# A change to a kernel

A Trainium2 kernel in Tile for eight cores. Each change is traced through the code before it is run; then its result is given, and at the end why.

## The inputs

From the reference program:

~~~python
kernel_name = 'mk_seq_preln_d1_jaxref_r8_27af44'
~~~

The reference program's inputs, by name, type and shape, before any split over the cores:

~~~text
L0_attn_x: bfloat16 [8, 256, 128]
L0_attn_W_xproj: bfloat16 [96, 128]
L0_attn_W_dt: bfloat16 [128, 64]
L0_attn_b_dt: bfloat16 [128]
L0_attn_A_log: bfloat16 [128, 16]
L0_attn_D: bfloat16 [128]
L0_ffn_router_weight: bfloat16 [8, 128]
L0_ffn_ff_pre_act_weight: bfloat16 [8, 512, 128]
L0_ffn_gate_weight: bfloat16 [8, 512, 128]
L0_ffn_ff_post_act_weight: bfloat16 [8, 128, 512]
~~~

## The kernel

This version passes the check below.

~~~python
import math
from contextlib import ExitStack
import ml_dtypes
import numpy as np
import concourse.bass as bass
from concourse import mybir
from concourse.kernels.custom_comms.mesh import tile_mesh_allgather_device
BF = mybir.dt.bfloat16
F32 = mybir.dt.float32
U32 = mybir.dt.uint32
ACT = mybir.ActivationFunctionType
ALU = mybir.AluOpType
AX = mybir.AxisListType
E = mybir.EngineType
GROUPS = [list(range(8))]
CAP, EPS = 640, 1.1920929e-07
DIAG = (False, False)
BANKS = {"ra": 2, "rb": 2, "po": 2}
ORDER = """
selx2:V selx1:P bn_0:V selx3:P ag_0:V lnv_0:S selx0:P ~12 Tw:PE exv_0:S xn_0:V expA:S bn_1:V wdtTc:S ~2 Tx_0:PE
selA3:V selA1:P wc:PE xT_0:S wcc:S bdf:V ag_1:V selA0:V ~2 z_0:PE lnv_1:S selA2:P wT0:PE exv_1:S za_0:S wBC:V xn_1:V
bc_0:PE ze_0:S mine0:V wT1:PE zl_0:S zm_0:V snd0:P bcc_0:S wT2:PE dl_0:V mine1:S Tx_1:PE dgD:P dx_0:V pd01:PE xT_1:S
Tr:PE px01:PE snd1:P mine2:S rwT:V px02:PE bt01:V ex01:S xi0:PE pd00:PE snd2:P z_1:PE cp02:S pd02:PE sc01:V px00:PE
za_1:S bc_1:PE ex02:S cp00:S bt02:V hc01:P zm_1:V bcc_1:S ~7 px03:PE bt00:V ze_1:S ex00:S sc02:V zl_1:S ~4 y01:PE
pd03:PE cp03:S ex03:S dl_1:V hc02:P bt03:V ~4 pd13:PE cy1:S cy2:S dx_1:V pd12:PE sc03:V ex13:S px13:PE px12:PE ex12:S
y02:PE pd10:PE sc00:V cp12:S pd11:PE hc03:P cp13:S ex11:S ~4 px10:PE bt12:V hc00:P y03:PE cy0:S bt13:V px11:PE ex10:S
sc12:V cp11:S cp10:S ~5 y00:PE bs0:V cy3:S hc12:P bt10:V ag0:V sc13:V r00:S r10:S tbl:S h20:V hc13:P bt11:V ~19
Th0:PE sc10:V hT0:S ~4 p01:PE g03:PE pc01:S p05:PE sc11:V hc10:P g00:PE si03:S lm0:PE p04:PE si00:S g07:PE lg0:V
x2c0:V pc04:S mx0:V hc11:V xi1:PE y12:PE y13:PE mi0:V si07:S dd0:V y10:PE y11:PE xf0:V g06:PE eb0:V ea0:P bs1:V
pc05:S g01:PE ag1:V th0:S r01:P si06:S p07:PE tp0:V tm0:V r11:P p06:PE tr0:V si01:S te0:V g04:PE m06:V es0:P pc07:S
g02:PE m01:P zs0:V si04:S h21:V p00:PE ua0:V p02:PE da0:V si02:S ub0:V Th1:PE m00:V o06:PE m04:P hT1:S g05:PE x2c1:S
g17:PE db0:V m02:V si05:S p12:PE lm1:PE m07:P si17:S rc0:V lg1:V ~1 g13:PE kw0:V mx1:V p14:PE pc12:S c06:V g16:PE
mi1:V dd1:V o02:PE xf1:V si13:S m05:P eb1:V o00:PE c02:V th1:S p16:PE si16:S tm1:V g12:PE c00:V o07:PE pc14:S tr1:V
ea1:P m16:V g10:PE tp1:P si12:S cn:PE p10:PE te1:P c07:V es1:P p13:PE cnc:S ua1:V si10:S zs1:V g14:PE csd:P m12:P
ub1:V m13:V o04:PE pc10:S g15:PE o05:PE c04:S da1:V db1:V p15:PE si15:S m10:P rc1:V c05:V a04:PE o16:PE si14:S kw1:V
p17:PE m15:V o01:PE c16:S g11:PE pc17:S m14:P c01:V o10:PE a16:PE si11:S o13:PE c10:V p03:PE c13:V o12:PE m17:P m03:V
p11:PE c12:S o14:PE m11:V a12:PE o15:PE c14:S o03:PE c15:S a14:PE o17:PE c03:V a15:PE fin0:V o11:PE c17:S send0:P
a17:PE c11:V fin1:V cs:V send1:P cm:V cf:V
"""
def input_shard_spec():
    s = ("core_a", "core_b", "hbm")
    return {
        "L0_attn_x": (s, None, None),
        "L0_ffn_ff_pre_act_weight": (s, None, None),
        "L0_ffn_gate_weight": (s, None, None),
        "L0_ffn_ff_post_act_weight": (s, None, None),
    }
def kernel(tc, ins, outs):
    nc = tc.nc
    bf = lambda a: np.ascontiguousarray(np.asarray(a).astype(ml_dtypes.bfloat16))
    p = np.arange(128)
    sely_d = nc.inline_tensor(bf((p // 16)[:, None] == np.arange(8)[None, :]), "c_sely")
    toks_d = nc.inline_tensor(np.arange(2048, dtype=np.float32), "c_toks")
    x, out = ins["L0_attn_x"], outs[0]
    V, S, P, T = nc.vector, nc.scalar, nc.gpsimd, nc.tensor
    with ExitStack() as st:
        cst = st.enter_context(tc.sbuf_pool(name="cst", bufs=1))
        wk = st.enter_context(tc.sbuf_pool(name="wk", bufs=3))
        ps = st.enter_context(tc.psum_pool(name="ps", bufs=1))
        sb = lambda shape, dt, name: cst.tile(shape, dt, name=name)
        bank = lambda tag, shape=(128, 512), dt=F32, bufs=2: ps.tile(list(shape), dt, tag=tag, name=tag, bufs=bufs)
        S.preload_act_table_set("natural_log_exp_and_others")
        x_sb = sb([128, 2, 128], BF, "x_sb")
        ident = sb([128, 128], BF, "ident")
        sely = sb([128, 8], BF, "sely")
        sel = sb([128, 2048], BF, "sel")
        wx = sb([96, 128], BF, "wx")
        wdt = sb([128, 64], BF, "wdt")
        alog = sb([128, 16], BF, "alog")
        bdt = sb([128, 1], BF, "bdt")
        dcol = sb([128, 1], BF, "dcol")
        rw = sb([8, 128], BF, "rw")
        wraw = [sb([128, 4, 128], BF, f"wraw{q}") for q in range(3)]
        mine = [sb([128, 512], BF, f"mine{q}") for q in range(3)]
        wall = [sb([128, 8, 512], BF, f"wall{q}") for q in range(3)]
        outb = [sb([128, 128], BF, f"outb{j}") for j in range(2)]
        oall = [sb([32, 8, 4, 128], BF, f"oall{j}") for j in range(2)]
        SP = nc.sync
        xv = x[0].rearrange("(j p) d -> j p d", p=128)
        SP.dma_start(x_sb[:, 0, :], xv[0])
        S.dma_start(wdt[:], ins["L0_attn_W_dt"][:, :])
        SP.dma_start(wx[:], ins["L0_attn_W_xproj"][:, :])
        S.dma_start(x_sb[:, 1, :], xv[1])
        SP.dma_start(alog[:], ins["L0_attn_A_log"][:, :])
        S.dma_start(bdt[:], ins["L0_attn_b_dt"][:].rearrange("(p o) -> p o", o=1))
        w1, wg, w2 = (ins["L0_ffn_ff_pre_act_weight"], ins["L0_ffn_gate_weight"], ins["L0_ffn_ff_post_act_weight"])
        SP.dma_start(wraw[0][:], wg[0].rearrange("(c p) h -> p c h", p=128))
        SP.dma_start(wraw[1][:], w1[0].rearrange("(c p) h -> p c h", p=128))
        SP.dma_start(wraw[2][:].rearrange("p a b -> p (a b)"), w2[0])
        SP.dma_start(sely[:], sely_d[:, :])
        SP.dma_start(dcol[:], ins["L0_attn_D"][:].rearrange("(p o) -> p o", o=1))
        SP.dma_start(rw[:], ins["L0_ffn_router_weight"][:, :])
        mytok = sb([128, 2], F32, "mytok")
        SP.dma_start(mytok[:], toks_d[bass.ds(SP.partition_id() * 256, 256)].rearrange("(j p) -> p j", p=128))
        ones = sb([128, 1], BF, "ones")
        cnt = sb([1, 32], F32, "cnt")
        pick = sb([128, 2, 2, 8], BF, "pick")
        call = sb([1, 8, 32], F32, "call")
        csum = sb([1, 8], F32, "csum")
        cmax = sb([1, 1], F32, "cmax")
        over = sb([1, 1], mybir.dt.int32, "over")
        cs = st.enter_context(ExitStack())
        cc = cs.enter_context(tc.collective(replica_groups=GROUPS, shared_outs=[t[:] for t in wall + oall + [call]], sems=4))
        cs.enter_context(tc.manual_schedule(engines={E.DVE, E.Activation, E.Pool, E.PE, E.SP}))
        P.memset(ones[:], 1.0)
        junk = sb([128, 256], BF, "junk")
        V.memset(junk[:], 0.0)
        idf = sb([128, 128], F32, "idf")
        P.iota(idf[:], [[1, 128]], base=0, channel_multiplier=-1, allow_small_or_imprecise_dtypes=True)
        iot = sb([128, 8], F32, "iot")
        P.iota(iot[:], [[1, 8]], base=0, channel_multiplier=0, allow_small_or_imprecise_dtypes=True)
        epst = sb([128, 1], F32, "epst")
        V.memset(epst[:], 1e-5)
        mhalf = sb([128, 1], F32, "mhalf")
        V.memset(mhalf[:], -0.5)
        dA = [[sb([128, 4, 128 + 2 * j], F32, f"dA{j}_{u}") for u in range(4)] for j in range(2)]
        bt = [[sb([128, 4, 128 + 2 * j], BF, f"bt{j}_{u}") for u in range(4)] for j in range(2)]
        for u in range(4):
            V.memset(dA[0][u][:, :, 0:1], 0.0)
            V.memset(dA[1][u][:, :, 0:2], 0.0)
            V.memset(bt[1][u][:, :, 0:1], 0.0)
        V.tensor_scalar(ident[:], idf[:], 0.0, None, ALU.is_equal)
        xln = sb([128, 2, 128], BF, "xln")
        xlnT = sb([128, 256], BF, "xlnT")
        xs = [xlnT[:, 0:128], xlnT[:, 128:256]]
        rstd = [sb([128, 1], F32, f"rstd{j}") for j in range(2)]
        mv = [sb([128, 2], F32, f"mv{j}") for j in range(2)]
        wdtT = sb([64, 128], BF, "wdtT")
        wBC = sb([128, 2, 8, 16], BF, "wBC")
        wcomb = sb([128, 128], BF, "wcomb")
        expA = sb([128, 16], BF, "expA")
        bdf = sb([128, 1], F32, "bdf")
        selA = [sb([128, 32, 16], BF, f"selA{u}") for u in range(4)]
        delta = [sb([128, 128], BF, f"delta{j}") for j in range(2)]
        dx = [sb([128, 128], BF, f"dx{j}") for j in range(2)]
        bc8 = [sb([128, 2, 128], BF, f"bc8{j}") for j in range(2)]
        zc = [sb([128, 128], F32, f"zc{j}") for j in range(2)]
        zr = [sb([128, 128], F32, f"zr{j}") for j in range(2)]
        rwT = sb([128, 8], BF, "rwT")
        diagD = sb([128, 128], BF, "diagD")
        dxr = [[sb([128, 4, 128], BF, f"dxr{j}_{u}") for u in range(4)] for j in range(2)]
        py = [bank(f"py{j}", bufs=1) for j in range(2)]
        fl = lambda t: t[:].rearrange("p a b -> p (a b)")
        v4 = lambda t: t[:].rearrange("p (a b) -> p a b", a=4)
        hs = [[sb([128, 4, 128 + 2 * j], BF, f"h{j}_{u}") for u in range(4)] for j in range(2)]
        hcs = [[sb([128, 4, 128], BF, f"hc{j}_{u}") for u in range(4)] for j in range(2)]
        x2 = [sb([128, 128], F32, f"x2{j}") for j in range(2)]
        h2 = [sb([128, 128], BF, f"h2{j}") for j in range(2)]
        h2T = [sb([128, 128], BF, f"h2T{j}") for j in range(2)]
        kw8 = [sb([128, 8], F32, f"kw8{j}") for j in range(2)]
        acc = [sb([128, 128], F32, f"acc{j}") for j in range(2)]
        diag = [sb([128, 1024], BF, f"diag{j}") if DIAG[j] else None for j in range(2)]
        h2k = [sb([128, 1024], BF, f"h2k{j}") if DIAG[j] else None for j in range(2)]
        bcast = lambda j, k: bc8[j][:, k, :].unsqueeze(1).broadcast_to([128, 4, 128])
        small = (("b1", 6), ("bst", 6), ("mv", 2), ("rs", 1), ("lg", 8), ("m8", 8), ("ixf", 2), ("dl", 8), ("th", 8), ("ta", 8), ("tb", 8), ("ex", 8),
                 ("zs", 1), ("es", 1), ("den", 1), ("t1", 8))
        L = [{n: sb([128, k], F32, f"{n}{j}") for n, k in small} for j in range(2)]
        for j in range(2):
            L[j].update({f"eq{k}": pick[:, j, k, :] for k in range(2)})
        ix = [sb([128, 8], U32, f"ix{j}") for j in range(2)]
        eng = {"V": V, "S": S, "P": P}
        cpy = lambda e, o, i: S.copy(o, i) if e == "S" else eng[e].tensor_copy(o, i)
        pt = {}
        ops = {}
        op = lambda name, fn, alloc=None: ops.__setitem__(name, (fn, alloc))
        wide = ((128, 1024), BF)
        def t_small(b):
            T.transpose(b[:64, :128], wdt[:], ident[:])
            T.transpose(b[:, 128:224], wx[:], ident[:96, :96])
        op("Tw", t_small, ("ra", *wide))
        op("wdtTc", lambda e: cpy(e, wdtT[:], pt["Tw"][:64, :128]))
        op("wc", lambda b: T.matmul(b[:, :128], wx[0:64, :], wdtT[:], start=True, stop=True), ("po",))
        op("wcc", lambda e: cpy(e, wcomb[:], pt["wc"][:, :128]))
        op("wBC", lambda e: cpy(e, wBC[:], pt["Tw"][:, 192:224].rearrange("p (k n) -> p k n", k=2).unsqueeze(2).broadcast_to([128, 2, 8, 16])))
        op("expA", lambda e: S.activation(expA[:], alog[:], ACT.Exp))
        op("bdf", lambda e: cpy(e, bdf[:], bdt[:]))
        for u in range(4):
            op(f"selx{u}", lambda e, u=u: cpy(e, sel[:, u * 512 : (u + 1) * 512].rearrange("p (a b) -> p a b", b=16),
                                              ident[:, u * 32 : (u + 1) * 32].unsqueeze(2).broadcast_to([128, 32, 16])))
        op("dgD", lambda e: eng[e].tensor_tensor(diagD[:], ident[:], dcol[:].broadcast_to([128, 128]), ALU.mult))
        for u in range(4):
            op(f"selA{u}", lambda e, u=u: eng[e].tensor_tensor(
                selA[u][:], ident[:, u * 32 : (u + 1) * 32].unsqueeze(2).broadcast_to([128, 32, 16]),
                expA[:].unsqueeze(1).broadcast_to([128, 32, 16]), ALU.mult))
        def front(j):
            d = L[j]
            op(f"bn_{j}", lambda e: V.bn_stats(d["b1"][:], x_sb[:, j, :]))
            op(f"ag_{j}", lambda e: V.bn_aggr(mv[j][:], d["b1"][:]))
            op(f"lnv_{j}", lambda e: S.activation(rstd[j][:], mv[j][:, 1:2], ACT.Ln, bias=epst[:]))
            op(f"exv_{j}", lambda e: S.activation(rstd[j][:], rstd[j][:], ACT.Exp, scale=-0.5))
            op(f"xn_{j}", lambda e: V.tensor_scalar(xln[:, j, :], x_sb[:, j, :], mv[j][:, 0:1], rstd[j][:], ALU.subtract, ALU.mult))
            op(f"Tx_{j}", lambda b: T.transpose(b[:, :128], xln[:, j, :], ident[:]), ("rb", *wide))
            op(f"xT_{j}", lambda e: cpy(e, xs[j], pt[f"Tx_{j}"][:, :128]))
            op(f"z_{j}", lambda b: T.matmul(b[:, :128], wcomb[:], xs[j], start=True, stop=True), ("po",))
            op(f"za_{j}", lambda e: S.activation(zc[j][:], pt[f"z_{j}"][:, :128], ACT.Abs, bias=bdf[:]))
            op(f"zm_{j}", lambda e: V.tensor_scalar(zr[j][:], pt[f"z_{j}"][:, :128], bdf[:], 0.0, ALU.add, ALU.max))
            op(f"ze_{j}", lambda e: S.activation(zc[j][:], zc[j][:], ACT.Exp, scale=-1.0))
            op(f"zl_{j}", lambda e: S.activation(zc[j][:], zc[j][:], ACT.Ln, bias=1.0))
            op(f"dl_{j}", lambda e: V.tensor_tensor(delta[j][:], zr[j][:], zc[j][:], ALU.add))
            op(f"dx_{j}", lambda e: V.tensor_tensor(dx[j][:], delta[j][:], xs[j], ALU.mult))
            def bcmm(b):
                for k in range(2):
                    T.matmul(b[:, k * 128 : (k + 1) * 128], wBC[:, k].rearrange("p a b -> p (a b)"), xs[j], start=True, stop=True)
            op(f"bc_{j}", bcmm, ("rb",))
            op(f"bcc_{j}", lambda e: cpy(e, fl(bc8[j]), pt[f"bc_{j}"][:, :256]))
            def res():
                T.matmul(py[j][:, :128], ident[:], x_sb[:, j, :], start=True, stop=False)
                T.matmul(py[j][:, :128], xs[j], diagD[:], start=False, stop=False)
            op(f"xi{j}", res)
        for j in range(2):
            front(j)
        winc = [None] * 3
        def weights(q):
            def wtr(b):
                for c in range(4):
                    T.transpose(b[:, c * 128 : (c + 1) * 128], wraw[q][:, c, :], ident[:])
            op(f"wT{q}", wtr, ("rb" if q == 1 else "ra", *wide))
            op(f"mine{q}", lambda e: cpy(e, mine[q][:], pt[f"wT{q}"][:, :512]))
            def snd(e):
                winc[q] = cc.remote_dma_broadcast_einops(wall[q][:], mine[q][:], remote_sem=cc.sems[0], repeat="R p f -> S p R f")
                if q == 2:
                    cc.wait_inc(cc.sems[0], sum(winc), acquire=[w[:] for w in wall])
            op(f"snd{q}", snd)
        for q in range(3):
            weights(q)
        op("Tr", lambda b: T.transpose(b[:, :8], rw[:], ident[:8, :8]), ("po", *wide))
        op("rwT", lambda e: cpy(e, rwT[:], pt["Tr"][:, :8]))
        def unit(j, u):
            def pd(b):
                for k in range(4):
                    T.matmul(b[:, k * 128 : (k + 1) * 128], selA[u][:, k * 8 : (k + 1) * 8, :].rearrange("p a b -> p (a b)"), delta[j][:], start=True, stop=True)
            def pdx(b):
                for k in range(4):
                    i = 4 * u + k
                    T.matmul(b[:, k * 128 : (k + 1) * 128], sel[:, i * 128 : (i + 1) * 128], dx[j][:], start=True, stop=True)
            def ymm():
                last = not DIAG[j] and sum(f"y{j}{v}" in done for v in range(4)) == 3
                for k in range(4):
                    i = 4 * u + k
                    T.matmul(py[j][:, i * 8 : (i + 1) * 8], hcs[j][u][:, k, :], sely[:], start=False, stop=last and k == 3)
            op(f"pd{j}{u}", pd, ("ra",))
            op(f"px{j}{u}", pdx, ("rb",))
            op(f"ex{j}{u}", lambda e: S.activation(dA[j][u][:, :, 1 + j :], v4(pt[f"pd{j}{u}"])[:, :, 1 - j :], ACT.Exp, scale=-1.0))
            op(f"cp{j}{u}", lambda e: cpy(e, fl(dxr[j][u]), pt[f"px{j}{u}"][:]))
            op(f"bt{j}{u}", lambda e: eng[e].tensor_tensor(
                bt[j][u][:, :, 2 * j :], dxr[j][u][:] if f"cp{j}{u}" in done else v4(pt[f"px{j}{u}"]), bcast(j, 0), ALU.mult))
            op(f"sc{j}{u}", lambda e: V.tensor_tensor_scan(fl(hs[j][u]), fl(dA[j][u]), fl(bt[j][u]), 0.0, ALU.mult, ALU.add))
            if j == 0:
                op(f"cy{u}", lambda e: cpy(e, bt[1][u][:, :, 1:2], hs[0][u][:, :, 127:128]))
            op(f"hc{j}{u}", lambda e: eng[e].tensor_tensor(hcs[j][u][:], hs[j][u][:, :, 2 * j :], bcast(j, 1), ALU.mult))
            op(f"y{j}{u}", ymm)
        for j in range(2):
            for u in range(4):
                unit(j, u)
        def route(j):
            d = L[j]
            res = lambda: py[j][:, :128]
            op(f"bs{j}", lambda e: V.bn_stats(d["bst"][:], res()))
            op(f"ag{j}", lambda e: V.bn_aggr(d["mv"][:], d["bst"][:]))
            def r0(e):
                if e == "S":
                    S.activation(d["rs"][:], d["mv"][:, 1:2], ACT.Ln, bias=epst[:])
                else:
                    P.tensor_tensor(d["rs"][:], d["mv"][:, 1:2], epst[:], ALU.add)
            def r1(e):
                if e == "S":
                    S.activation(d["rs"][:], d["rs"][:], ACT.Exp, scale=-0.5)
                else:
                    P.tensor_tensor(d["rs"][:], d["rs"][:], mhalf[:], ALU.pow)
            op(f"r0{j}", r0)
            op(f"r1{j}", r1)
            op(f"x2c{j}", lambda e: cpy(e, x2[j][:], res()))
            op(f"h2{j}", lambda e: V.tensor_scalar(h2[j][:], res(), d["mv"][:, 0:1], d["rs"][:], ALU.subtract, ALU.mult))
            op(f"Th{j}", lambda b: T.transpose(b[:, :128], h2[j][:], ident[:]), ("po", *wide))
            op(f"hT{j}", lambda e: cpy(e, h2T[j][:], pt[f"Th{j}"][:, :128]))
            op(f"lm{j}", lambda b: T.matmul(b[:, :8], h2T[j][:], rwT[:], start=True, stop=True), ("po",))
            op(f"lg{j}", lambda e: cpy(e, d["lg"][:], pt[f"lm{j}"][:, :8]))
            op(f"mx{j}", lambda e: V.max(d["m8"][:], d["lg"][:]))
            op(f"mi{j}", lambda e: V.max_index(ix[j][:], d["m8"][:], d["lg"][:]))
            op(f"xf{j}", lambda e: cpy(e, d["ixf"][:], ix[j][:, 0:2]))
            op(f"ea{j}", lambda e: eng[e].tensor_scalar(d["eq0"], iot[:], d["ixf"][:, 0:1], None, ALU.is_equal))
            op(f"eb{j}", lambda e: eng[e].tensor_scalar(d["eq1"], iot[:], d["ixf"][:, 1:2], None, ALU.is_equal))
            op(f"dd{j}", lambda e: eng[e].tensor_scalar(d["dl"][:], d["m8"][:], d["m8"][:, 0:1], None, ALU.subtract))
            op(f"th{j}", lambda e: S.activation(d["th"][:], d["dl"][:], ACT.Tanh, scale=0.5))
            op(f"tp{j}", lambda e: eng[e].tensor_scalar(d["ta"][:], d["th"][:], 1.0, None, ALU.add))
            op(f"tm{j}", lambda e: eng[e].tensor_scalar(d["tb"][:], d["th"][:], -1.0, 1.0, ALU.mult, ALU.add))
            op(f"tr{j}", lambda e: V.reciprocal(d["tb"][:], d["tb"][:]))
            op(f"te{j}", lambda e: eng[e].tensor_tensor(d["ex"][:], d["ta"][:], d["tb"][:], ALU.mult))
            op(f"zs{j}", lambda e: V.reduce_sum(d["zs"][:], d["ex"][:], AX.X))
            op(f"es{j}", lambda e: eng[e].tensor_tensor(d["es"][:], d["ex"][:, 0:1], d["ex"][:, 1:2], ALU.add))
            op(f"da{j}", lambda e: V.scalar_tensor_tensor(d["den"][:], d["zs"][:], EPS, d["es"][:], ALU.mult, ALU.max))
            op(f"db{j}", lambda e: V.scalar_tensor_tensor(d["den"][:], d["den"][:], EPS, d["es"][:], ALU.mult, ALU.max))
            op(f"ua{j}", lambda e: V.tensor_scalar(d["t1"][:], d["eq0"], d["ex"][:, 0:1], None, ALU.mult))
            op(f"ub{j}", lambda e: V.scalar_tensor_tensor(d["t1"][:], d["eq1"], d["ex"][:, 1:2], d["t1"][:], ALU.mult, ALU.add))
            op(f"rc{j}", lambda e: V.reciprocal(d["den"][:], d["den"][:]))
            op(f"kw{j}", lambda e: V.tensor_scalar(kw8[j][:], d["t1"][:], d["den"][:], None, ALU.mult))
        for j in range(2):
            route(j)
        def count(b):
            T.matmul(b[:1, :32], ones[:], pick[:].rearrange("p j k e -> p (j k e)"), start=True, stop=True)
        def csend(e):
            inc = cc.remote_dma_broadcast_einops(call[:], cnt[:], remote_sem=cc.sems[3], repeat="R p f -> S p R f")
            cc.wait_inc(cc.sems[3], inc, acquire=[call[:]])
        op("cn", count, ("po",))
        op("cnc", lambda e: cpy(e, cnt[:], pt["cn"][:1, :32]))
        op("csd", csend)
        op("cs", lambda e: V.reduce_sum(csum[:], call[:].rearrange("p r (g e) -> p e (r g)", e=8), AX.X))
        op("cm", lambda e: V.reduce_max(cmax[:], csum[:], AX.X))
        op("cf", lambda e: V.tensor_scalar(over[:], cmax[:], float(CAP), None, ALU.is_gt))
        op("tbl", lambda e: S.preload_act_table(ACT.Silu))
        sg = [[sb([128, 512], BF, f"sg{j}{e}") for e in range(8)] for j in range(2)]
        pr = {(j, e): sb([128, 512], BF, f"pr{j}{e}") for j in range(2) for e in range(8) if f"pc{j}{e}" in ORDER}
        act = [[sb([128, 512], BF, f"act{j}{e}") for e in range(8)] for j in range(2)]
        ev = {(j, e): sb([128, 128], BF, f"ev{j}{e}") for j in range(2) for e in range(8) if f"c{j}{e}:S" in ORDER}
        chained = [False, False]
        def expert(j, x):
            def mm(b, w, src):
                for c in range(4):
                    T.matmul(b[:, c * 128 : (c + 1) * 128], wall[w][:, x, c * 128 : (c + 1) * 128], src, start=True, stop=True)
            op(f"g{j}{x}", lambda b: mm(b, 0, h2T[j][:]), ("ra",))
            op(f"si{j}{x}", lambda e: S.activation(sg[j][x][:], pt[f"g{j}{x}"][:], ACT.Silu))
            op(f"p{j}{x}", lambda b: mm(b, 1, h2k[j][:, x * 128 : (x + 1) * 128] if DIAG[j] else h2T[j][:]), ("rb",))
            op(f"pc{j}{x}", lambda e: cpy(e, pr[j, x][:], pt[f"p{j}{x}"][:]))
            op(f"m{j}{x}", lambda e: eng[e].tensor_tensor(act[j][x][:], pr[j, x][:] if f"pc{j}{x}" in done else pt[f"p{j}{x}"][:], sg[j][x][:], ALU.mult))
            ch = lambda c: slice(c * 128, (c + 1) * 128)
            if DIAG[j]:
                op(f"dg{j}{x}", lambda e: S.activation(diag[j][:, ch(x)], ident[:], ACT.Copy, scale=kw8[j][:, x : x + 1]) if e == "S" else
                   eng[e].tensor_scalar(diag[j][:, ch(x)], ident[:], kw8[j][:, x : x + 1], None, ALU.mult))
                if x < 2:
                    f4 = slice(x * 512, (x + 1) * 512)
                    op(f"hk{j}{x}", lambda b: T.matmul(b[:], h2[j][:], diag[j][:, f4], start=True, stop=True), ("rb",))
                    op(f"kc{j}{x}", lambda e: cpy(e, h2k[j][:, f4], pt[f"hk{j}{x}"][:]))
                def post():
                    last = sum(f"o{j}{v}" in done for v in range(8)) == 7
                    for c in range(4):
                        T.matmul(py[j][:, :128], act[j][x][:, ch(c)], wall[2][:, x, ch(c)], start=False, stop=last and c == 3)
                op(f"o{j}{x}", post)
            else:
                def post(b):
                    for c in range(4):
                        T.matmul(b[:, :128], act[j][x][:, ch(c)], wall[2][:, x, ch(c)], start=c == 0, stop=c == 3)
                op(f"o{j}{x}", post, ("po",))
                def comb(e):
                    o, k = pt[f"o{j}{x}"][:, :128], kw8[j][:, x : x + 1]
                    if e == "S":
                        S.activation(ev[j, x][:], o, ACT.Copy, scale=k)
                    else:
                        V.scalar_tensor_tensor(acc[j][:], o, k, acc[j][:] if chained[j] else x2[j][:], ALU.mult, ALU.add)
                        chained[j] = True
                def addup():
                    k, n = sum(f"a{j}{v}" in done for v in range(8)), sum(f"a{j}{v}:" in ORDER for v in range(8))
                    T.matmul(py[j][:, 128:256], ident[:], ev[j, x][:], start=k == 0, stop=k == n - 1)
                op(f"c{j}{x}", comb)
                op(f"a{j}{x}", addup)
        def send(j):
            def go(e):
                inc = cc.remote_dma_broadcast_einops(oall[j][:], outb[j][:], remote_sem=cc.sems[1 + j], repeat="R (p q) f -> S p R q f", sizes=dict(q=4))
                cc.wait_inc(cc.sems[1 + j], inc, acquire=[oall[j][:]])
                SP.dma_start(out.rearrange("b (j p q) d -> j p b q d", p=32, q=4)[j], oall[j][:])
            if DIAG[j]:
                op(f"fin{j}", lambda e: cpy(e, outb[j][:], py[j][:, :128]))
            else:
                op(f"fin{j}", lambda e: V.tensor_tensor(outb[j][:], acc[j][:] if chained[j] else x2[j][:], py[j][:, 128:256], ALU.add))
            op(f"send{j}", go)
        for j in range(2):
            for x in range(8):
                expert(j, x)
            send(j)
        done = set()
        for word in ORDER.split():
            if word[0] == "~":
                for _ in range(int(word[1:])):
                    T.matmul(py[0 if "xi1" in done else 1][:, 256:512], junk[:, :128], junk[:], start=True, stop=True)
                continue
            name, _, e = word.partition(":")
            fn, alloc = ops[name]
            if alloc:
                tag, *how = alloc
                pt[name] = bank(tag, *how, bufs=BANKS[tag])
                fn(pt[name])
            elif e == "PE":
                fn()
            else:
                fn(e)
            done.add(name)
        flag = nc.values_load(over[:1, :1], min_val=0, max_val=1)
        cs.close()
        with tc.If(flag > 0), tc.sbuf_pool(name="fb", bufs=1) as fp:
            fb = lambda shape, dt, name: fp.tile(shape, dt, name=name)
            wloc = nc.dram_tensor("wloc", [8, 256], F32)
            wgat = nc.dram_tensor("wgat", [8, 8, 256], F32)
            row = fb([128, 8, 2, 256], F32, "row")
            hit = sel[:].rearrange("p (r t) -> p r t", r=8)
            ctok = row[:, :4].rearrange("p r e t -> p (r e t)")
            P.iota(ctok, [[1, 2048]], base=0, channel_multiplier=0, allow_small_or_imprecise_dtypes=True)
            w8 = fb([128, 2, 8], F32, "w8")
            sw = fb([128, 2, 8], F32, "sw")
            before = [fb([128, 8, 256], BF, f"before{j}") for j in range(2)]
            outf, gall = fb([128, 256], BF, "outf"), fb([128, 8, 256], BF, "gall")
            den, fsel = fb([128, 2], F32, "fden"), fb([128, 2, 8], F32, "fsel")
            rk, ws = fb([128, 2], F32, "rk"), fb([128, 1], F32, "ws")
            for j in range(2):
                d = L[j]
                V.scalar_tensor_tensor(den[:, j : j + 1], d["zs"][:], EPS, d["es"][:], ALU.mult, ALU.max)
                V.reciprocal(den[:, j : j + 1], den[:, j : j + 1])
                V.tensor_tensor(fsel[:, j, :], d["eq0"], d["eq1"], ALU.add)
                V.tensor_scalar(fsel[:, j, :], fsel[:, j, :], -1.0, None, ALU.add)
                V.tensor_scalar(sw[:, j, :], d["t1"][:], den[:, j : j + 1], None, ALU.mult)
                V.tensor_tensor(w8[:, j, :], sw[:, j, :], fsel[:, j, :], ALU.add)
                V.tensor_scalar(fl(before[j]), ctok, mytok[:, j : j + 1], None, ALU.is_lt)
            with nc.allow_non_contiguous_dma("routing weights, token-major to expert-major"):
                for j in range(2):
                    SP.dma_start(wloc[:, j * 128 : (j + 1) * 128].rearrange("e p -> p e"), w8[:, j, :])
            tile_mesh_allgather_device(tc, wgat[:], wloc[:], replica_groups=GROUPS)
            for e in range(8):
                if e % 2 == 0:
                    src = wgat[:, e : e + 2, :].rearrange("r e t -> r (e t)").unsqueeze(0)
                    SP.dma_start(row[:].rearrange("p r e t -> p r (e t)"), src.broadcast_to([128, 8, 512]))
                r = row[:, :, e % 2, :]
                for j in range(2):
                    me = w8[:, j, e : e + 1]
                    V.tensor_scalar(hit, r, me, None, ALU.is_gt)
                    V.reduce_sum(rk[:, 0:1], sel[:], AX.X)
                    V.scalar_tensor_tensor(hit, r, me, before[j][:], ALU.is_equal, ALU.mult)
                    V.reduce_sum(rk[:, 1:2], sel[:], AX.X)
                    V.tensor_tensor(rk[:, 0:1], rk[:, 0:1], rk[:, 1:2], ALU.add)
                    V.tensor_scalar(rk[:, 0:1], rk[:, 0:1], float(CAP), None, ALU.is_lt)
                    V.tensor_tensor(sw[:, j, e : e + 1], sw[:, j, e : e + 1], rk[:, 0:1], ALU.mult)
            for j in range(2):
                V.reduce_sum(ws[:], sw[:, j, :], AX.X)
                V.tensor_scalar(ws[:], ws[:], EPS, None, ALU.max)
                V.reciprocal(ws[:], ws[:])
                V.tensor_scalar(sw[:, j, :], sw[:, j, :], ws[:], None, ALU.mult)
                for e in range(8):
                    bg, bp, bo = bank("ra"), bank("rb"), bank("po")
                    sgt, at = sg[j][e], act[j][e]
                    for c in range(4):
                        ch = slice(c * 128, (c + 1) * 128)
                        T.matmul(bg[:, ch], wall[0][:, e, ch], h2T[j][:], start=True, stop=True)
                        T.matmul(bp[:, ch], wall[1][:, e, ch], h2T[j][:], start=True, stop=True)
                    S.activation(sgt[:], bg[:], ACT.Silu)
                    V.tensor_tensor(at[:], bp[:], sgt[:], ALU.mult)
                    for c in range(4):
                        ch = slice(c * 128, (c + 1) * 128)
                        T.matmul(bo[:, :128], at[:, ch], wall[2][:, e, ch], start=c == 0, stop=c == 3)
                    dst = outf[:, j * 128 : (j + 1) * 128] if e == 7 else x2[j][:]
                    V.scalar_tensor_tensor(dst, bo[:, :128], sw[:, j, e : e + 1], x2[j][:], ALU.mult, ALU.add)
            tile_mesh_allgather_device(tc, gall[:], outf[:], "R p f -> S p R f", replica_groups=GROUPS)
            SP.dma_start(out.rearrange("b (j p) d -> p b j d", p=128), gall[:].rearrange("p b (j d) -> p b j d", j=2))
~~~

## The check

Each version is built for the chip and then run in the instruction-level simulator with its race detector on. The run must end, and the outputs must be finite and agree with the reference within bounds. A version can fail by a data race, a semaphore race, a deadlock, NaN or inf, wrong values, a read of memory that it has not written, or a refusal by the build. The simulator fills memory that was never written with NaN and refuses most reads of bytes that still belong to an earlier tile. Tile gives a tile its slot at its first write; tiles of one tag take their slots in the order in which the code first writes them, while other ready work may be reordered; a deadlock over slots is found when the kernel is built.

## Change 1, to the kernel above

~~~diff
--- before.py
+++ after.py
@@ -25,7 +25,7 @@
 pd03:PE cp03:S ex03:S dl_1:V hc02:P bt03:V ~4 pd13:PE cy1:S cy2:S dx_1:V pd12:PE sc03:V ex13:S px13:PE px12:PE ex12:S
 y02:PE pd10:PE sc00:V cp12:S pd11:PE hc03:P cp13:S ex11:S ~4 px10:PE bt12:V hc00:P y03:PE cy0:S bt13:V px11:PE ex10:S
 sc12:V cp11:S cp10:S ~5 y00:PE bs0:V cy3:S hc12:P bt10:V ag0:V sc13:V r00:S r10:S tbl:S h20:V hc13:P bt11:V ~19
-Th0:PE sc10:V hT0:S ~4 p01:PE g03:PE pc01:S p05:PE sc11:V hc10:P g00:PE si03:S lm0:PE p04:PE si00:S g07:PE lg0:V
+Th0:PE sc10:V hT0:S ~4 p01:PE g03:PE pc01:S p05:PE sc11:P hc10:P g00:PE si03:S lm0:PE p04:PE si00:S g07:PE lg0:V
 x2c0:V pc04:S mx0:V hc11:V xi1:PE y12:PE y13:PE mi0:V si07:S dd0:V y10:PE y11:PE xf0:V g06:PE eb0:V ea0:P bs1:V
 pc05:S g01:PE ag1:V th0:S r01:P si06:S p07:PE tp0:V tm0:V r11:P p06:PE tr0:V si01:S te0:V g04:PE m06:V es0:P pc07:S
 g02:PE m01:P zs0:V si04:S h21:V p00:PE ua0:V p02:PE da0:V si02:S ub0:V Th1:PE m00:V o06:PE m04:P hT1:S g05:PE x2c1:S
@@ -244,7 +244,7 @@
             op(f"cp{j}{u}", lambda e: cpy(e, fl(dxr[j][u]), pt[f"px{j}{u}"][:]))
             op(f"bt{j}{u}", lambda e: eng[e].tensor_tensor(
                 bt[j][u][:, :, 2 * j :], dxr[j][u][:] if f"cp{j}{u}" in done else v4(pt[f"px{j}{u}"]), bcast(j, 0), ALU.mult))
-            op(f"sc{j}{u}", lambda e: V.tensor_tensor_scan(fl(hs[j][u]), fl(dA[j][u]), fl(bt[j][u]), 0.0, ALU.mult, ALU.add))
+            op(f"sc{j}{u}", lambda e: (P if (j,u)==(1,1) else V).tensor_tensor_scan(fl(hs[j][u]), fl(dA[j][u]), fl(bt[j][u]), 0.0, ALU.mult, ALU.add))
             if j == 0:
                 op(f"cy{u}", lambda e: cpy(e, bt[1][u][:, :, 1:2], hs[0][u][:, :, 127:128]))
             op(f"hc{j}{u}", lambda e: eng[e].tensor_tensor(hcs[j][u][:], hs[j][u][:, :, 2 * j :], bcast(j, 1), ALU.mult))
~~~

### Trace

1. Hunk 1 changes one word in `ORDER`: `sc11:V` becomes `sc11:P`, in the same place. Hunk 2 changes the engine inside the `sc{j}{u}` lambda: `(P if (j,u)==(1,1) else V).tensor_tensor_scan(...)`. Buffers touched are `hs[1][1]` (written) and `dA[1][1]`, `bt[1][1]` (read). No tile, PSUM bank, tag, semaphore or shape changes.

2. Does the late-bound lambda pick the right engine? It sits inside `def unit(j, u)`, so each call has its own `j, u`. `unit(0,0)` gives `sc00` on V, `unit(0,3)` gives `sc03` on V, `unit(1,1)` gives `sc11` on P, and `unit(1,3)` gives `sc13` on V. The lambda ignores `e`, and the only `ORDER` word with `:P` for a scan is `sc11:P`. Word and engine agree, and exactly one of eight scans moves.

3. Shapes. `hs[1][1]` and `bt[1][1]` are `[128, 4, 130]` BF; `dA[1][1]` is `[128, 4, 130]` F32. `fl` makes each `[128, 520]`. All come from `cst`, the SBUF pool. GpSimd cannot touch PSUM, as the Trainium skill's PSUM page states, and no operand here is PSUM: `px11` lies in PSUM but is read by `bt11:V`, not by the scan. All three start on partition 0. The memory rule closes.

4. Who writes the bytes before the scan? Columns 0:2 of `dA[1][1]` come from `V.memset(dA[1][u][:, :, 0:2], 0.0)`. Columns 2..129 come from `ex11`: for j=1, `dA[j][u][:, :, 1 + j :]` is 2: and the source is `[:, :, 0:]`, 128 wide. Column 0 of `bt[1][1]` is memset, column 1 is `cy1:S`, and columns 2: are `bt11:V`. `ORDER` has `cy1:S`, then `ex11:S`, then `bt11:V`, then `sc11:P`. All 520 elements are written under those names; nothing unwritten is read.

5. Could the move leave a race? Formerly `bt11:V` to `sc11:V` was one engine; now it crosses V to P. Tile tracks tile accesses and emits the waits, and the kernel uses none by hand on these tiles. The reader is `hc11:P`: `hcs[j][u][:], hs[j][u][:, :, 2 * j :]`. That is now P after P. The GPSIMD page warns that consecutive Pool instructions do not order the Q7 cores among themselves. Here both start on partition 0 with 128 partitions, so core k reads partitions 16k..16k+15 that it wrote; `hc10:P` also lies between. Dependency tracking adds its own ordering. No race is found.

6. Could the Pool queue deadlock? The Pool order around it is `hc12, hc13, sc11, hc10, hc11, ea0`. `sc11` waits for `bt11:V`, `cy1:S`, `ex11:S`, all earlier in `ORDER`. `hc10` waits for `sc10:V`, whose inputs also precede it. On V, `sc10` needs `bt10`, `cy0`, `ex10`, none of which needs `sc11`. `y11:PE` needs `hc11:P`, a later word. Every dependency points backward, so no cycle. `cy1` reads `hs[0][1]`, not `hs[1][1]`, so no carry depends on the moved scan.

7. Values. Column 0 has dA=0, bt=0, so state resets to 0; column 1 has dA=0 and bt=carry; then the recurrence runs. If the instruction executes on Pool with the same semantics, values match. No fault there.

8. Is `tensor_tensor_scan` a legal instruction on GpSimd? It is a recurrence along the free dimension with an FP32 operand and a BF operand. The Trainium skill's VectorE page names `tensor_tensor_scan` among the Vector instructions; the GPSIMD page's engine table gives Pool elementwise two-input work, partition reduction, gather and `iota`, and does not list a scan. The skill does not say outright that Pool lacks one. Within the kernel, the operations that may go to either engine use `eng[e]` (`bt`, `hc`, `selA`, `ea`), while the scan was fixed on `V`. That is no proof, but no printed line shows a Pool scan, and the diff had to rewrite the body to obtain one. This suspicion stays open.

9. Weighing. Data flow, initialisation, queue order and memory spaces all hold. The one unclosed point is operation legality on GpSimd. If it is unsupported, the builder or the instruction verifier refuses the kernel before any simulation, which would come first. If it is supported, the version passes; the riskiest access is then `hc11:P` reading `hs[1][1]`, closed by equal partitions and tracked dependencies. The forecast leans to a refusal by the build, with real doubt.

Verdict before the run: the build refuses it (chance of passing: 42 in 100).

### Result

The version was refused by the build.

~~~text
ValueError: I-652: Engine Pool is invalid for TensorScalarPtr instruction. Must be DVE. A tensor_tensor_scan runs only on the Vector engine (DVE), and the compiler refuses the program. Use nc.vector.tensor_tensor_scan
~~~

## Trying a fix

Step 8 left this open: the message says that a `tensor_tensor_scan`, a TensorScalarPtr instruction there, is invalid on Pool and must be DVE. Hunk 2 issues `sc11` so. Pool needs the same recurrence from `tensor_tensor` and `tensor_copy`, instructions it already runs; returning the scan to `V` would drop the move.

~~~diff
--- before.py
+++ after.py
@@ -145,4 +145,6 @@
         hs = [[sb([128, 4, 128 + 2 * j], BF, f"h{j}_{u}") for u in range(4)] for j in range(2)]
         hcs = [[sb([128, 4, 128], BF, f"hc{j}_{u}") for u in range(4)] for j in range(2)]
+        prun = sb([128, 4, 130], F32, "prun")
+        pprod = sb([128, 4, 130], F32, "pprod")
         x2 = [sb([128, 128], F32, f"x2{j}") for j in range(2)]
         h2 = [sb([128, 128], BF, f"h2{j}") for j in range(2)]
@@ -245,5 +247,20 @@
             op(f"bt{j}{u}", lambda e: eng[e].tensor_tensor(
                 bt[j][u][:, :, 2 * j :], dxr[j][u][:] if f"cp{j}{u}" in done else v4(pt[f"px{j}{u}"]), bcast(j, 0), ALU.mult))
-            op(f"sc{j}{u}", lambda e: (P if (j,u)==(1,1) else V).tensor_tensor_scan(fl(hs[j][u]), fl(dA[j][u]), fl(bt[j][u]), 0.0, ALU.mult, ALU.add))
+            def scan(e):
+                if e == "V":
+                    V.tensor_tensor_scan(fl(hs[j][u]), fl(dA[j][u]), fl(bt[j][u]), 0.0, ALU.mult, ALU.add)
+                    return
+                n, a = 128 + 2 * j, dA[j][u]
+                P.tensor_copy(prun[:], bt[j][u][:])
+                s = 1
+                while s < n:
+                    P.tensor_tensor(pprod[:, :, s:n], a[:, :, s:n], prun[:, :, 0 : n - s], ALU.mult)
+                    P.tensor_tensor(prun[:, :, s:n], prun[:, :, s:n], pprod[:, :, s:n], ALU.add)
+                    if 2 * s < n:
+                        P.tensor_tensor(pprod[:, :, s:n], a[:, :, s:n], a[:, :, 0 : n - s], ALU.mult)
+                        P.tensor_copy(a[:, :, s:n], pprod[:, :, s:n])
+                    s *= 2
+                P.tensor_copy(hs[j][u][:], prun[:])
+            op(f"sc{j}{u}", scan)
             if j == 0:
                 op(f"cy{u}", lambda e: cpy(e, bt[1][u][:, :, 1:2], hs[0][u][:, :, 127:128]))
~~~

Every Pool instruction is now a copy, multiply or add in SBUF. Steps 1 to 128 cover all 130 columns; the zeros in column 0 of `dA[1][1]` keep the four rows apart, and `pprod` keeps shifted reads off the bytes being written. `dA[1][1]` has no later reader. New risks are 4160 bytes more per partition, a changed order of fp32 rounding, and the builder's view of the Pool instructions; all look small. Chance of passing: 86 in 100.

The patched version passed the check.

The run confirms that the arithmetic rebuilt on Pool builds and agrees with the reference; it was not run on a chip. The patch cures the fault and keeps the move. It gives up the single scan for 32 Pool instructions and overwrites `dA[1][1]`. "Every Pool instruction" holds only for the new scan: `r11` uses `ALU.pow`. Nor does "column 0" keep the rows apart: the `[:, :, s:n]` slices never cross one.

## Why change 1 failed

The operation itself limits the engine: the recurrence instruction belongs to the Vector engine, a rule that the build's message states outright. Before the change, the literal `V` in the `sc{j}{u}` lambda protected all eight scans, whatever engine a word in `ORDER` named. Operands, shapes and ordering play no part.

On a chip. The build refuses this version, so no program exists and nothing reaches a chip.

The trace in hindsight. The forecast was right. Step 8 decided it, by asking whether the scan is legal on GpSimd. Side claims in steps 3, 5, 6, 8 and 9 are false. Step 3 says `px11` "is read by `bt11:V`": `cp11:S` precedes `bt11:V`, so `cp11` reads that PSUM tile and `bt11` reads `dxr[1][1]`. Step 5 says "The reader is `hc11:P`", and step 9 repeats it: `ORDER` has `hc11:V`, so that dependency runs from Pool to Vector. Step 6 lists `hc11` in the Pool order and says "`y11:PE` needs `hc11:P`": the Pool order is `hc12`, `hc13`, `sc11`, `hc10`, `ea0`. Every dependency still points to an earlier word. Step 8 says the GPSIMD page's engine table "gives Pool elementwise two-input work": that table sends such work to VectorE and lists GPSIMD under what not to use. None of this touches the refusal. The patched version keeps the work of `sc11` on Pool without the refused instruction.

To carry over. When a change moves a `tensor_tensor_scan` to another engine, check first that the engine accepts that instruction: here the builder takes it only on the Vector engine, however sound the data flow is.
